# A change to a kernel

A Trainium2 kernel in raw Bass. Each change is traced through the code before it is run; then its result is given, and at the end why.

## The inputs

From the reference program:

~~~python
kernel_name = 'mk_gnn_ffn_d2_gnn_r8_5d7cdc'
~~~

The reference program's inputs, by name, type and shape:

~~~text
x: float32 [1250, 1024]
src: int32 [21250]
dst: int32 [21250]
L0_gnn_W_self0: float32 [1024, 1024]
L0_gnn_W_neigh0: float32 [1024, 1024]
L0_gnn_b0: float32 [1024]
L0_gnn_W_self1: float32 [1024, 1024]
L0_gnn_W_neigh1: float32 [1024, 1024]
L0_gnn_b1: float32 [1024]
L0_ffn_G1_R: float32 [1, 32, 4, 32]
L0_ffn_G2_R: float32 [4, 16, 1, 16]
L0_ffn_G1_I: float32 [1, 32, 4, 32]
L0_ffn_G2_I: float32 [4, 16, 1, 16]
L0_ffn_bias_real: float32 [512]
L0_ffn_bias_imag: float32 [512]
L1_gnn_W: float32 [1024, 1024]
L1_gnn_a: float32 [1, 2048]
L1_ffn_norm_weight: float32 [1024]
L1_ffn_router_weight: float32 [8, 1024]
L1_ffn_gate_up_weight: float32 [8, 704, 1024]
L1_ffn_down_weight: float32 [8, 1024, 352]
L1_ffn_residual_alpha: float32 []
~~~

## The kernel

This version passes the check below. Parts that the changes do not touch are left out, as marked.

~~~python
import numpy as np
import concourse.bass as bass
from concourse import mybir
from contextlib import ExitStack
F32 = mybir.dt.float32
F32R = mybir.dt.float32r
ALU = mybir.AluOpType
ACT = mybir.ActivationFunctionType
AX = mybir.AxisListType
N, P, D = 1250, 125, 1024
T, K, H = N // P, D // 128, D // 2
BASE = 16512
# ... lines 13 to 16 left out
WH_AT = RAW_AT + W_BYTES
WL_AT = WH_AT + W_BYTES
GH_AT = WL_AT + W_BYTES
GL_AT = GH_AT + G_BYTES
# ... lines 21 to 56 left out
class Dense:
    SLOTS = Consts.SLOTS
    UNFOLDED = 3
    def __init__(self, nc, const, ctx, weights, wh, wl, gh, gl, counts, scores):
        self.nc, self.const, self.weights = nc, const, weights
        self.wh, self.wl, self.gh, self.gl, self.scores = wh, wl, gh, gl, scores
# ... lines 63 to 66 left out
        local = Map(nc, RAW_AT, "dense")
# ... lines 68 to 75 left out
        local = Map(nc, self.unfold_at, "dense")
# ... lines 77 to 79 left out
        local = Map(nc, LOCAL_AT, "dense")
# ... lines 81 to 91 left out
        local = Map(nc, GL_AT, "dense_ffn")
        local.at = GL_AT + G_BYTES - 6 * 4 * D
# ... lines 94 to 99 left out
class WeightSlices:
    def __init__(self, nc, d, name, index, before):
        sem = lambda s: nc.alloc_semaphore(f"{name}_{s}")
        self.d, self.index, self.before = d, index, before
        self.next_unfolded = index + 1 == d.UNFOLDED
        self.high, self.low, self.used = sem("w_high"), sem("w_low"), sem("w_used")
    def convert(self, act, k):
# ... lines 107 to 112 left out
        act.activation(d.wh[:, k, :], d.raw[:, n % d.SLOTS, :], ACT.Copy).then_inc(self.high, 1)
# ... lines 114 to 120 left out
    def split(self, dve, k):
        d, n = self.d, self.index * K + k
        dve.wait_ge(self.high, k + 1)
        dve.tensor_tensor(d.wl[:, k, :], d.raw[:, n % d.SLOTS, :], d.wh[:, k, :].bitcast(F32), ALU.subtract).then_inc(self.low, 1)
class Aggregate:
    def __init__(self, nc, d, name, index, before, xt_in, counts_by_src, counts_loaded, bias, residual, out):
        sem = lambda s: nc.alloc_semaphore(f"{name}_{s}")
        self.d, self.before, self.after = d, before, None
# ... lines 129 to 259 left out
    def vector(self, dve):
        for k in range(K - 1):
            self.w.split(dve, k)
        if self.before is not None:
            self.before.vector_tail(dve)
        self.w.split(dve, K - 1)
# ... lines 266 to 274 left out
    def tensor(self, pe):
# ... lines 276 to 291 left out
        def slice_of(u, j, k):
            cols = slice(j * H, (j + 1) * H)
            xt = d.xt[1]
            pe.matmul(d.own[u][j][0:P, :], xt[:, 0, k, :], d.wh[:, k, cols], start=k == 0, stop=False)
            pe.matmul(d.own[u][j][0:P, :], xt[:, 0, k, :], d.wl[:, k, cols], start=False, stop=False)
            return pe.matmul(d.own[u][j][0:P, :], xt[:, 1, k, :], d.wh[:, k, cols], start=False, stop=k == K - 1)
# ... lines 298 to 311 left out
        def own_last():
            pe.wait_ge(self.xt_loaded, 16 * T)
            for k in range(K):
                if k == K // 2:
                    self.after.turn(pe, 0, 0, 0)
# ... lines 317 to 335 left out
class Project:
    def __init__(self, nc, d, name, index, before, rows, result, normalize=False, relu=False, xt_out=None,
                 bias=None, out=None, score_w=None, counts_ahead=None, unfold=None):
        sem = lambda s: nc.alloc_semaphore(f"{name}_{s}")
        self.d, self.before, self.after = d, before, None
        before.after = self
# ... lines 342 to 362 left out
        if result != "split":
# ... lines 364 to 469 left out
    def unfold_all(self, pool):
# ... lines 471 to 473 left out
        local = Map(self.d.nc, self.d.unfold_at, "unfold")
# ... lines 475 to 490 left out
        with pool.Fori(0, KT) as k:
            done = [0]
            def then(ins):
                done[0] += 1
                ins.then_inc(self.unfold_step, 1)
                pool.wait_ge(self.unfold_step, steps * k + done[0])
            pool.wait_ge(self.unfold_stored, 64 * k)
            for part in range(2):
                for b in range(2):
                    bs = slice(b * HB, (b + 1) * HB)
                    cols = slice(b * HB * E, (b + 1) * HB * E)
                    then(pool.tensor_tensor(terms[:, :, :, :],
                                            first[:, part, bass.ds(k, 1), :, bs].rearrange("p o c b -> p (o c) b").unsqueeze(3).broadcast_to([128, C, HB, E]),
                                            second[:, part, :, :].unsqueeze(2).broadcast_to([128, C, HB, E]), ALU.mult))
# ... lines 505 to 507 left out
            then(pool.tensor_tensor(minus[:, :], zero[:, :].broadcast_to([128, H]), w_part[1][:, :], ALU.subtract))
            pool.tensor_tensor(taken[:, :], zero[:, :], zero[:, :], ALU.add)
            for src, i, j in ((w_part[0], 0, 0), (w_part[0], 1, 1), (w_part[1], 0, 1), (minus, 1, 0)):
                pool.dma_start(w_out[bass.ds(k * 128 + i * H, 128), j * H:(j + 1) * H], src[:, :]).then_inc(self.unfold_stored, 16)
# ... lines 512 to 564 left out
    def stats_of(self, dve, t, u, pair):
        d = self.d
        dve.wait_ge(self.x_loaded[u], LANDED * (pair + 1))
        if not self.normalize:
            return
        for j in range(2):
            dve.bn_stats(d.stats[u][:, 6 * j:6 * j + 6], d.x[u][:, j * H:(j + 1) * H]).then_inc(self.stats_ready, 1)
        dve.wait_ge(self.stats_ready, 2 * t + 2)
        dve.memset(d.waits[:, :], 0.0)
        dve.bn_aggr(d.moments[u][:, :], d.stats[u][:, :]).then_inc(self.moments_ready, 1)
    def apply(self, dve, t, u):
        d = self.d
        if not self.normalize:
            return
        dve.wait_ge(self.rstd_ready, t + 1)
        if self.result == "residual":
            if isinstance(t, int) and t == 0:
                dve.wait_ge(self.before.agg_ready, 2 * T)
            else:
                dve.wait_ge(self.turned_ready, t)
        dve.tensor_scalar(self.xn_of(u)[:, :], d.x[u][:, :], d.moments[u][:, 0:1], d.rstd[u][:, 0:1],
                          ALU.subtract, ALU.mult).then_inc(self.xn_ready, 1)
    def prepare_first(self, dve):
        self.stats_of(dve, 0, 0, 0)
        self.apply(dve, 0, 0)
    def turn_low(self, dve, t, u):
        d = self.d
        for r in range(2):
            dve.wait_ge(self.xt_high, 2 * t + r + 1)
            low, high = d.xt[u][:, 1, 4 * r:4 * r + 4, :], d.xt[u][:, 0, 4 * r:4 * r + 4, :].bitcast(F32)
            if self.relu:
                ins = dve.scalar_tensor_tensor(low, d.turned[r], 0.0, high, ALU.max, ALU.subtract)
            else:
                ins = dve.tensor_tensor(low, d.turned[r], high, ALU.subtract)
        ins.then_inc(self.xt_low, 1)
    def result_of(self, dve, t, u, pair):
        d = self.d
        for j in range(2):
# ... lines 603 to 609 left out
            else:
                dve.wait_ge(self.acc_high, 2 * t + j + 1)
                if self.result == "scores":
                    for c in range(2):
                        dve.wait_ge(self.scored, 4 * t)
                        dve.tensor_tensor_reduce(d.products[j][:, c, :], d.own[u][j][0:P, :], d.att_row[:, c, cols],
                                                 1.0, 0.0, ALU.mult, ALU.add,
# ... lines 617 to 619 left out
                dve.tensor_tensor(low, d.own[u][j][0:P, :], high.bitcast(F32), ALU.subtract).then_inc(self.acc_free, 1)
# ... lines 621 to 624 left out
    def vector(self, dve):
        for k in range(K // 2):
            self.w.split(dve, k)
        self.turn_low(dve, 0, 0)
        self.w.split(dve, 4)
        self.w.split(dve, 5)
        self.stats_of(dve, 1, 1, 0)
        self.w.split(dve, 6)
        self.apply(dve, 1, 1)
        self.w.split(dve, 7)
# ... lines 635 to 638 left out
        with dve.Fori(0, T // 2 - 1) as pair:
            for u in range(2):
                self.stats_of(dve, pair * 2 + (u + 2), u, pair + 1)
                self.apply(dve, pair * 2 + (u + 2), u)
# ... lines 643 to 651 left out
    def turn(self, pe, t, u, pair):
        d = self.d
        if self.normalize:
            pe.wait_ge(self.xn_ready, t + 1)
        else:
            pe.wait_ge(self.x_loaded[u], LANDED * (pair + 1))
        if isinstance(t, int) and t == 0:
            self.before.turned_free(pe)
        else:
            pe.wait_ge(self.xt_low, t)
        for k in range(K):
            ins = pe.transpose(d.turned[k // 4][:, k % 4, :], self.xn_of(u)[:, k * 128:(k + 1) * 128], d.ident)
            if k == K - 1:
                ins.then_inc(self.turned_ready, 1)
    def tensor(self, pe):
        d = self.d
        def slice_of(u, j, k):
            cols = slice(j * H, (j + 1) * H)
            pe.matmul(d.own[u][j][0:P, :], d.xt[u][:, 0, k, :], d.wh[:, k, cols], start=k == 0, stop=False)
            pe.matmul(d.own[u][j][0:P, :], d.xt[u][:, 0, k, :], d.wl[:, k, cols], start=False, stop=False)
            return pe.matmul(d.own[u][j][0:P, :], d.xt[u][:, 1, k, :], d.wh[:, k, cols], start=False, stop=k == K - 1)
        def first_products():
            self.before.banks_free(pe, 0)
            pe.wait_ge(self.xt_low, 1)
            for k in range(K):
                if k == K - 2:
                    self.turn(pe, 1, 1, 0)
# ... lines 679 to 691 left out
        def products_last():
            pe.wait_ge(self.y_ready if self.result == "residual" else self.acc_free, 2 * T - 4)
            pe.wait_ge(self.xt_low, T)
            for k in range(K):
                if k == K // 2 and isinstance(self.after, Project):
                    self.after.turn(pe, 0, 0, 0)
# ... lines 698 to 706 left out
        self.turn(pe, 2, 0, 1)
        products(1, 1, 1, True)
        with pe.Fori(1, T // 2 - 1) as pair:
            for u in range(2):
                t = pair * 2 + u
                products(t, u, 0, False)
                self.turn(pe, t + 1, 1 - u, pair + u)
                products(t, u, 1, False)
        products(T - 2, 0, 0, False)
        self.turn(pe, T - 1, 1, T // 2 - 1)
# ... lines 717 to 722 left out
def dense_phase(nc, const, wh, wl, gh, gl, counts, scores, counts_loaded, xt0, xt1, counts_by_src, stored_rows, stored_counts, x, h0, x1, x2,
                w_self0, w_neigh1, w_self1, w_ffn, att_w, bias0, bias1, train1, train2, ffn_bias, att_a):
    with ExitStack() as ctx:
        d = Dense(nc, const, ctx, [w_self0, w_neigh1, w_self1, w_ffn, att_w], wh, wl, gh, gl, counts, scores)
        self0 = Aggregate(nc, d, "self0", 0, None, xt0, counts_by_src, counts_loaded[0], bias0, None, h0)
        self0.stored_rows, self0.stored_counts = stored_rows, stored_counts
        neigh1 = Project(nc, d, "neigh1", 1, self0, h0, "split", relu=True, xt_out=xt1,
# ... lines 730 to 759 left out
CHUNKS = 168
STEP = 4
RING = 16
COLUMNS = CHUNKS + STEP
NONE = 2047
CLOSE = 8
WINDOW = 50
WINDOWS = N // WINDOW
WQ = WINDOW * T
WINDOW_SLOT = [0, 1, 0, 1, 2]
def count_project_phase(nc, name, const, edges_dst_chunks, edges_src_cols, edges_dst_cols, first_w, next_w, rows, xt_out,
                        wh, wl, gh, gl, counts_by_src, counts_by_dst, counts_ahead):
# ... lines 772 to 776 left out
    with ExitStack() as ctx:
        ps = lambda s, shape: ctx.enter_context(nc.psum_tensor(f"{name}_{s}", shape, F32))
        local = Map(nc, RAW_AT, name)
        hot_row = local("hot_row", [128, RING, WQ], F16)
        hot_column = local("hot_column", [128, RING, P + 3], F16)
        local.at = max(local.at, RAW_AT + 4 * D * (const.SLOTS + 1))
        by_dst_last = Map(nc, local.at, name)("by_dst_last", [P, N])
        row_in = [local(f"row_in{i}", [128, COLUMNS]) for i in range(3)]
        iota = local("iota", [128, WQ], F16)
        base = local("base", [128, WINDOWS])
        row_no = local("row_no", [128, COLUMNS])
        column_no = local("column_no", [128, COLUMNS])
        bounds = local("bounds", [1, WINDOWS], I32)
# ... lines 790 to 794 left out
        stats = [local(f"stats{u}", [P, 12]) for u in range(2)]
        moments = [local(f"moments{u}", [P, 2]) for u in range(2)]
        rstd = [local(f"rstd{u}", [P, 1]) for u in range(2)]
        by_dst = local("by_dst", [P, N])
        assert local.at <= WH_AT, local.at
        local = Map(nc, LOCAL_AT, name)
        xt = [local(f"xt{u}", [128, 2, K, P], F32R) for u in range(2)]
        by_src = [local(f"by_src{u}", [P, T, P], F32R) for u in range(2)]
        assert local.at <= HANDED_AT, local.at
        row_nine = 9 * DG * 4 + -(9 * DG * 4) % 32
        x = [Map(nc, at + row_nine, name)(f"x{u}", [P, D]) for u, at in enumerate((GL_AT, GH_AT))]
        assert row_nine + 4 * D <= G_BYTES
        local = Map(nc, GH_AT, name)
        iota_i = local("iota_i", [128, WQ], I32)
        base_i = local("base_i", [128, WINDOWS], I32)
        chunks_i = local("chunks_i", [CHUNKS // 2, 2, EDGE_TILE], I32)
# ... lines 811 to 819 stand in the diff
        below_last, after_first = local("below_last", [WINDOWS, CHUNKS]), local("after_first", [WINDOWS, CHUNKS])
        node_i = local("node_i", [WINDOWS, 2], I32)
        node = local("node", [WINDOWS, 2])
        begun, inside = local("begun", [WINDOWS, CHUNKS]), local("inside", [WINDOWS, CHUNKS])
        first_of, last_of = local("first_of", [WINDOWS, CHUNKS]), local("last_of", [WINDOWS, CHUNKS])
        first, after, last, packed = (local(s, [WINDOWS, 1]) for s in ("first", "after", "last", "packed"))
        assert local.at <= GH_AT + row_nine, local.at
        w_raw = Map(nc, GL_AT, name)("w_raw", [128, K, D])
        ident = const.ident
        counted = [ps(f"counted{b}", [128, 512]) for b in range(2)]
        acc = [ps(f"acc{j}", [128, 512]) for j in range(2)]
        turned = [ps(f"turned{r}", [128, 4, P]) for r in range(2)]
        count_turned = [ps(f"count_turned{b}", [128, 512]) for b in range(2)]
        made = sem("made")
        const_made = sem("const_made")
        consts = sem("consts")
# ... lines 836 to 843 left out
        packed_up = sem("packed_up")
        bounds_ready = sem("bounds_ready")
# ... lines 846 to 868 left out
        w_high = sem("w_high")
        w_low = sem("w_low")
# ... lines 871 to 880 left out
        def window_of(eng, v, q):
            w = eng.value_load(bounds[0:1, bass.ds(q * 5 + v, 1)], min_val=256, max_val=CHUNKS * 256 + CHUNKS - 1)
# ... lines 883 to 885 left out
        def _(sp):
            def load_x(t, u):
                move_rows(sp, x[u][:, :], node_rows(rows, t), x_loaded[u])
# ... lines 889 to 892 left out
            def store_by_dst(t):
                sp.wait_ge(by_dst_ready, 3 * t + 3)
                move_rows(sp, counts_by_dst[:, :, bass.ds(t, 1), :].rearrange("t d o s -> d (t o) s"),
                          (by_dst_last if fixed(t) and t == T - 1 else by_dst)[:, :].rearrange("d (t s) -> d t s", s=P), dst_stored)
            def step(t, u, q):
                sp.wait_ge(xt_low, t + 1)
                sp.dma_start(xt_out[bass.ds(t, 1), :, :, :, :].rearrange("o p a k n -> (o p) a k n"),
                             xt[u][:, :, :, :].bitcast(F32)).then_inc(xt_stored[u], 16)
                if not fixed(t) or t + 2 < T:
                    sp.wait_ge(turned_ready, t + 1)
                    load_x(t + 2, u)
                if not (fixed(t) and t == 0):
                    store_by_dst(t - 1)
                if fixed(t) and t == T - 1:
                    sp.wait_ge(src_stored[0], LANDED * (T // 2 - 1))
# ... lines 908 to 917 stand in the diff
        def _(pool):
            pool.iota(const.square[:, :], pattern=[[1, 128]], base=0, channel_multiplier=-1).then_inc(const_made, 1)
            pool.memset(const.power[:, :], -0.5).then_inc(const_made, 1)
            pool.memset(const.eps[:, :], 1e-5).then_inc(const_made, 1)
            pool.iota(below_last_i[:, :], pattern=[[1, 2], [2, CHUNKS // 2]], base=1 - CHUNKS, channel_multiplier=0).then_inc(made, 1)
            pool.iota(after_first_i[:, :], pattern=[[1, 2], [2, CHUNKS // 2]], base=1, channel_multiplier=0).then_inc(made, 1)
            pool.iota(node_i[:, :], pattern=[[WINDOW, 2]], base=0, channel_multiplier=WINDOW).then_inc(made, 1)
            pool.iota(iota_i[:, :], pattern=[[1, WQ]], base=0, channel_multiplier=0).then_inc(made, 1)
            pool.iota(base_i[:, :], pattern=[[WQ, WINDOWS]], base=0, channel_multiplier=0).then_inc(made, 1)
            pool.wait_ge(const_made, 3)
            def rstd_of(t, u):
                pool.wait_ge(moments_ready, t + 1)
                pool.tensor_tensor(rstd[u][:, :], moments[u][:, 1:2], const.eps[:, :], ALU.add).then_inc(var_eps, 1)
                pool.wait_ge(var_eps, t + 1)
                pool.tensor_tensor(rstd[u][:, :], rstd[u][:, :], const.power[:, :], ALU.pow).then_inc(rstd_ready, 1)
# ... lines 933 to 947 left out
        def _(act):
            def turn(t, u, q):
                act.wait_ge(turned_ready, t + 1)
                if not (fixed(t) and t < 2):
                    act.wait_ge(acc_ready, 2 * t - 2)
                    act.wait_ge(xt_stored[u], 16 * q)
                for r in range(2):
                    act.activation(xt[u][:, 0, 4 * r:4 * r + 4, :], turned[r][:, :, :], ACT.Copy).then_inc(xt_high, 1)
            def evict(v, q):
                act.wait_ge(counted_ready, q * 5 + (v + 1))
                for n, (u, d0, at, dn) in enumerate(PARTS[v]):
# ... lines 959 to 961 left out
                    ins = act.activation(by_src[u][:, :, d0:d0 + dn],
                                         counted[v % 2][0:P, at * T:(at + dn) * T].rearrange("b (d a) -> b a d", a=T), ACT.Copy)
# ... lines 964 to 978 left out
            def step(t, u, q):
# ... lines 980 to 982 left out
                if not before:
                    high(t, 0)
                    turn(t + 1, 1, 0)
# ... lines 986 to 988 left out
                elif u == 0:
# ... lines 990 to 992 left out
                    turn(t + 1, 1, q)
# ... lines 994 to 998 left out
                else:
# ... lines 1000 to 1002 left out
                    if more:
                        turn(t + 1, 0, q + 1)
# ... lines 1005 to 1016 left out
            for i in range(W_PARTS):
                ks = slice(i * K // W_PARTS, (i + 1) * K // W_PARTS)
                act.dma_start(w_raw[:, ks, :], parts[:, ks, :]).then_inc(w_loaded[i], 16)
            for k in range(K):
                if k % (K // W_PARTS) == 0:
                    act.wait_ge(w_loaded[k * W_PARTS // K], 16)
                if k == K // 2:
                    turn(0, 0, 0)
                act.activation(wh[:, k, :], w_raw[:, k, :], ACT.Copy).then_inc(w_high, 1)
            tiles(act, step)
        @block.vector
        def _(dve):
            n = [0]
            def then(ins, wait=True):
                n[0] += 1
                ins.then_inc(step_done, 1)
                if wait:
                    dve.wait_ge(step_done, n[0])
            done = dve.alloc_register(f"{name}_hot_made")
            dve.reg_mov(done, 0)
            def stats_of(t, u, q):
                dve.wait_ge(x_loaded[u], LANDED * (q + 1))
                for j in range(2):
                    dve.bn_stats(stats[u][:, 6 * j:6 * j + 6], x[u][:, j * H:(j + 1) * H]).then_inc(stats_ready, 1)
                dve.wait_ge(stats_ready, 2 * t + 2)
                dve.memset(waits[:, :], 0.0)
                dve.bn_aggr(moments[u][:, :], stats[u][:, :]).then_inc(moments_ready, 1)
            def apply(t, u):
                dve.wait_ge(rstd_ready, t + 1)
                dve.tensor_scalar(x[u][:, :], x[u][:, :], moments[u][:, 0:1], rstd[u][:, 0:1],
                                  ALU.subtract, ALU.mult).then_inc(xn_ready, 1)
            def turn(t, u):
                for r in range(2):
                    dve.wait_ge(xt_high, 2 * t + r + 1)
                    ins = dve.tensor_tensor(xt[u][:, 1, 4 * r:4 * r + 4, :], turned[r][:, :, :],
                                            xt[u][:, 0, 4 * r:4 * r + 4, :].bitcast(F32), ALU.subtract)
                ins.then_inc(xt_low, 1)
            def low(t, j):
                dve.wait_ge(acc_high, 2 * t + j + 1)
                part = lambda g: g[0:P, bass.ds(t, 1), j * H:(j + 1) * H].rearrange("p o n -> p (o n)")
                dve.tensor_tensor(part(gl), acc[j][0:P, :], part(gh).bitcast(F32), ALU.subtract).then_inc(acc_free, 1)
            def rows_in(v, w):
                dve.tensor_scalar(row_in[WINDOW_SLOT[v]][:, :], row_no[:, :], base[:, bass.ds(w, 1)], None,
                                  ALU.subtract).then_inc(row_in_ready, 1)
            def hots(v, q):
# ... lines 1062 to 1064 left out
                rows_of = row_in[WINDOW_SLOT[v]]
                with dve.Fori(begin, end, STEP) as c:
# ... lines 1067 to 1069 left out
                    of_column, of_row = column_no[:, bass.ds(c, STEP)], rows_of[:, bass.ds(c, STEP)]
# ... lines 1071 to 1074 left out
                if not fixed(w) or w + 1 < WINDOWS:
                    rows_in((v + 1) % 5, w + 1)
            def step(t, u, q):
                more = not fixed(t) or t + 1 < T
                ahead = not fixed(t) or t + 2 < T
                if u == 0:
                    hots(1, q)
                else:
                    hots(4, q)
                low(t, 0)
                if more:
                    turn(t + 1, 1 - u)
                if u == 0:
                    hots(2, q)
                if ahead:
                    stats_of(t + 2, u, q + 1)
                if u == 0:
                    hots(3, q)
                elif more:
                    hots(0, q + 1)
                low(t, 1)
# ... lines 1096 to 1101 stand in the diff
            dve.wait_ge(chunks_loaded, 16)
            then(dve.tensor_copy(chunks_f[:, :, :], chunks_i[:, :, :]))
            dve.tensor_reduce(least[:, :], chunks_f[:, :, :], AX.X, ALU.min).then_inc(ends_ready, 1)
            dve.tensor_reduce(most[:, :], chunks_f[:, :, :], AX.X, ALU.max).then_inc(ends_ready, 1)
            dve.wait_ge(made, 5)
            then(dve.tensor_copy(below_last[:, :], below_last_i[:, :]), False)
            then(dve.tensor_copy(after_first[:, :], after_first_i[:, :]), False)
# ... lines 1109 to 1114 stand in the diff
            then(dve.tensor_scalar(begun[:, :], least_row[:, :], node[:, 1:2], None, ALU.is_lt))
            then(dve.scalar_tensor_tensor(inside[:, :], most_row[:, :], node[:, 0:1], begun[:, :], ALU.is_ge, ALU.mult))
            then(dve.tensor_tensor(first_of[:, :], below_last[:, :], inside[:, :], ALU.mult), False)
            then(dve.tensor_tensor(last_of[:, :], after_first[:, :], inside[:, :], ALU.mult))
            then(dve.tensor_reduce(first[:, :], first_of[:, :], AX.X, ALU.min), False)
            then(dve.tensor_reduce(last[:, :], last_of[:, :], AX.X, ALU.max))
            then(dve.tensor_scalar(first[:, :], first[:, :], float(CHUNKS - 1), None, ALU.add))
            then(dve.tensor_scalar(after[:, :], first[:, :], 1.0, None, ALU.add))
# ... lines 1123 to 1152 stand in the diff
            hots(0, 0)
            tiles(dve, step)
            dve.wait_ge(deg_ready, T)
            dve.tensor_scalar(const.dinv[:, :], const.dinv[:, :], 1.0, None, ALU.max).then_inc(consts, 1)
            dve.wait_ge(consts, 3)
            dve.reciprocal(const.dinv[:, :], const.dinv[:, :]).then_inc(deg_ready, 1)
        @block.tensor
        def _(pe):
            pe.wait_ge(consts, 2)
            pe.sem_inc(hot_free, RING)
            done = pe.alloc_register(f"{name}_hot_used")
            pe.reg_mov(done, 0)
            def turn(t, u):
                pe.wait_ge(xn_ready, t + 1)
                pe.wait_ge(xt_low, t)
                for k in range(K):
                    ins = pe.transpose(turned[k // 4][:, k % 4, :], x[u][:, k * 128:(k + 1) * 128], ident[0:P, 0:P])
                ins.then_inc(turned_ready, 1)
            def count(v, q):
                begin, end = window_of(pe, v, q)
                bank = counted[v % 2]
# ... lines 1174 to 1195 left out
            def products(t, u, j, ks=range(K)):
# ... lines 1197 to 1200 left out
                for k in ks:
                    if fixed(t) and t == 0 and j == 0:
                        pe.wait_ge(w_low, k + 1)
                    pe.matmul(acc[j][0:P, :], xt[u][:, 0, k, :], wh[:, k, cols], start=k == 0, stop=False)
                    pe.matmul(acc[j][0:P, :], xt[u][:, 0, k, :], wl[:, k, cols], start=False, stop=False)
                    ins = pe.matmul(acc[j][0:P, :], xt[u][:, 1, k, :], wh[:, k, cols], start=False, stop=k == K - 1)
                if ks[-1] == K - 1:
                    ins.then_inc(acc_ready, 1)
            def step(t, u, q):
# ... lines 1210 to 1212 left out
                if not before:
                    products(t, u, 0)
                    turn(t + 1, 1)
# ... lines 1216 to 1218 left out
                elif u == 0:
# ... lines 1220 to 1222 left out
                    turn(t + 1, 1)
# ... lines 1224 to 1228 left out
                else:
# ... lines 1230 to 1232 left out
                    if more:
                        turn(t + 1, 0)
# ... lines 1235 to 1246 left out
            for b, end in enumerate((least, most)):
                for h in range(2):
                    cols = slice(h * CHUNKS // 2, (h + 1) * CHUNKS // 2)
                    pe.matmul(count_turned[b][0:WINDOWS, cols], end[:, h:h + 1].broadcast_to([CHUNKS // 2, WINDOWS]),
                              ident[0:CHUNKS // 2, 0:CHUNKS // 2], start=True, stop=True).then_inc(ends_up, 1)
            pe.wait_ge(packed_ready, 1)
            pe.matmul(counted[1][0:1, 0:WINDOWS], packed[:, :], ident[0:WINDOWS, 0:WINDOWS], start=True, stop=True).then_inc(packed_up, 1)
            turn(0, 0)
            pe.wait_ge(bounds_ready, 1)
# ... lines 1256 to 1264 left out
def attention_phase(nc, name, rows, counts_by_dst, scores, norm_w, router_t, gh, gl, base, tokens, logits):
# ... lines 1266 to 1271 left out
    with ExitStack() as ctx:
        ps = lambda s, shape: ctx.enter_context(nc.psum_tensor(f"{name}_{s}", shape, F32))
        local = Map(nc, RAW_AT, name)
# ... lines 1275 to 1286 left out
        local = Map(nc, LOCAL_AT, name)
# ... lines 1288 to 1354 left out
        def _(sp):
# ... lines 1356 to 1359 left out
            def load_x(t, u):
                move_rows(sp, x[u][:, :], node_rows(rows, t), x_loaded[u])
# ... lines 1362 to 1370 left out
            def finish(t, u, q):
# ... lines 1372 to 1374 left out
                if not fixed(t) or t + 2 < T:
                    sp.wait_ge(base_stored[u], LANDED * q + LANDED)
                    load_x(t + 2, u)
            for t in range(2):
                load_counts(t, t)
                load_x(t, t)
# ... lines 1381 to 1391 left out
        def _(pool):
# ... lines 1393 to 1406 left out
            def step(t, u, q):
                done = [0]
                def then(ins):
                    done[0] += 1
                    ins.then_inc(pool_step, 1)
                    pool.wait_ge(pool_step, 8 * t + done[0])
# ... lines 1413 to 1421 left out
                then(pool.tensor_tensor(meansq[u][:, :], var, rstd[u][:, :], ALU.mult))
                then(pool.tensor_tensor(meansq[u][:, :], meansq[u][:, :], rstd[u][:, :], ALU.mult))
                then(pool.tensor_tensor(meansq[u][:, :], meansq[u][:, :], eps_rms[:, :], ALU.add))
                then(pool.tensor_tensor(rrms[u][:, :], meansq[u][:, :], power[:, :], ALU.pow))
                pool.tensor_tensor(both[u][:, :], rstd[u][:, :], rrms[u][:, :], ALU.mult).then_inc(both_ready, 1)
                then(pool.tensor_tensor(base_scale[u][:, :], rstd[u][:, :], one[:, :], ALU.add))
                then(pool.tensor_tensor(mean_part[u][:, :], mean, rstd[u][:, :], ALU.mult))
                pool.tensor_tensor(base_bias[u][:, :], zero[:, :], mean_part[u][:, :], ALU.subtract).then_inc(bias_ready, 1)
# ... lines 1430 to 1433 left out
        def _(act):
# ... lines 1435 to 1446 left out
            def turn(t):
                act.wait_ge(turned_ready, t + 1)
                act.wait_ge(logit_ready, t)
                for r in range(2):
                    ins = act.activation(token_t[:, 4 * r:4 * r + 4, :], turned[r], ACT.Copy)
                ins.then_inc(token_t_ready, 1)
# ... lines 1453 to 1475 left out
            def step(t, u, q):
# ... lines 1477 to 1480 left out
                if not (fixed(t) and t < 2):
                    turn(t - 2)
# ... lines 1483 to 1498 left out
            turn(T - 2)
# ... lines 1500 to 1502 left out
            turn(T - 1)
            logit(T - 1)
        @block.vector
        def _(dve):
# ... lines 1507 to 1509 left out
            def edge_leaky(t, u):
                dve.wait_ge(z_ready, t + 1)
                dve.wait_ge(weight_ready, t)
                dve.scalar_tensor_tensor(e[:, :, :], z[u][:, :, :], 0.1, z[u][:, :, :], ALU.mult, ALU.max).then_inc(leaky_ready, 1)
            def edge_weight(t, u, q):
# ... lines 1515 to 1517 left out
                dve.scalar_tensor_tensor(weight[:, :, :], e[:, :, :], LARGEST, counts[u][:, :, :], ALU.min, ALU.mult).then_inc(weight_ready, 1)
            def edge_low(t, u):
                dve.wait_ge(ph_ready, t + 1)
                dve.tensor_tensor(pl[u][:, :, :], weight[:, :, :], ph[u][:, :, :].bitcast(F32), ALU.subtract).then_inc(pl_ready, 1)
            def step(t, u, q):
# ... lines 1523 to 1546 left out
                dve.scalar_tensor_tensor(token[u][:, :], x[u][:, :], moments[u][:, 0:1], nw_row[:, :],
                                         ALU.subtract, ALU.mult).then_inc(centred_ready, 1)
# ... lines 1549 to 1557 left out
        def _(pe):
# ... lines 1559 to 1579 left out
            def turn(t, u):
                pe.wait_ge(token_ready, t + 1)
                pe.wait_ge(token_t_ready, t)
                pe.wait_ge(logit_read, t)
                for k in range(K):
                    ins = pe.transpose(turned[k // 4][:, k % 4, :], token[u][:, k * 128:(k + 1) * 128], ident[:, :])
                ins.then_inc(turned_ready, 1)
# ... lines 1587 to 1591 left out
            def step(t, u, q):
                third(t, u, 0)
                if not (fixed(t) and t < 2):
                    turn(t - 2, u)
# ... lines 1596 to 1601 left out
            for t in range(T - 2, T):
                turn(t, t % 2)
# ... lines 1604 to 1641 left out
def route_phase(nc, name, buffers, logits, alpha, gate_up_t, down_t):
    sem = lambda s: nc.alloc_semaphore(f"{name}_{s}")
    E = EXPERTS
    with ExitStack() as ctx:
        ps = lambda s, shape: ctx.enter_context(nc.psum_tensor(f"{name}_{s}", shape, F32))
        local = Map(nc, buffers.place.at, name)
# ... lines 1648 to 1713 left out
        w_high = sem("w_high")
        def split_low(eng, pieces):
            for p in pieces:
                ups, downs = PIECES[p]
                eng.wait_ge(w_high, p + 1)
                if ups:
                    ks = slice(*ups)
                    eng.tensor_tensor(buffers.up_w[:, 0, 1, ks, :], buffers.up_raw[:, ks, :],
                                      buffers.up_w[:, 0, 0, ks, :].bitcast(F32), ALU.subtract)
                for d in downs:
                    eng.tensor_tensor(buffers.down_w[:, 0, 1, d, :], buffers.down_raw[:, d, :],
                                      buffers.down_w[:, 0, 0, d, :].bitcast(F32), ALU.subtract)
        block = ctx.enter_context(nc.Block())
        @block.sync
        def _(sp):
            sp.dma_start(lg[:, :, :], logits).then_inc(loaded, 16)
            sp.dma_start(scale[:, :], alpha.broadcast_to([P, 1])).then_inc(scale_loaded, 16)
            for p in range(4):
                buffers.load_piece(sp, gate_up_t, down_t, 0, p, raw_loaded[p])
        @block.gpsimd
        def _(pool):
            pool.iota(first_slot_i[:, :], pattern=[[BLOCK, SLOT_BLOCKS + 1]], base=0, channel_multiplier=0).then_inc(made, 1)
            pool.iota(expert_i[:, :, :], pattern=[[0, T], [1, E]], base=0, channel_multiplier=0).then_inc(made, 1)
            pool.iota(node_i[:, :], pattern=[[P, T]], base=0, channel_multiplier=1).then_inc(made, 1)
            pool.iota(square[:, :], pattern=[[1, P]], base=0, channel_multiplier=-1).then_inc(made, 1)
            pool.iota(steps_i[:, :, :], pattern=[[0, E], [BLOCK, T - 1]], base=BLOCK, channel_multiplier=0).then_inc(made, 1)
            pool.iota(block_i[:, :, :], pattern=[[1, BLOCKS], [0, E]], base=0, channel_multiplier=0).then_inc(made, 1)
            pool.iota(sign_i[:, :, :], pattern=[[0, E // 2], [2, 2]], base=-1, channel_multiplier=0).then_inc(made, 1)
# ... lines 1742 to 1748 stand in the diff
            act.activation(lg[:, :, :], lg[:, :, :], ACT.Exp).then_inc(expd, 1)
            act.wait_ge(down_cleared, 1)
            for p, (ups, downs) in enumerate(PIECES):
                act.wait_ge(raw_loaded[p], 16 * PIECE_LOADS[p])
                if ups:
                    ins = act.activation(buffers.up_w[:, 0, 0, slice(*ups), :], buffers.up_raw[:, slice(*ups), :], ACT.Copy)
                for d in downs:
                    ins = act.activation(buffers.down_w[:, 0, 0, d, :], buffers.down_raw[:, d, :], ACT.Copy)
                ins.then_inc(w_high, 1)
        @block.tensor
        def _(pe):
            pe.wait_ge(both_ready, 1)
            rhs = both[:, :, :].rearrange("p t e -> p (t e)")
            pe.matmul(place_ps[0:P, :], below[:, :], rhs, start=True, stop=True).then_inc(placed, 1)
            pe.matmul(count_ps[0:P, :], ones[:, :], rhs, start=True, stop=True).then_inc(placed, 1)
# ... lines 1764 to 1768 left out
        def _(dve):
            n = [0]
            def then(ins, wait=True):
                n[0] += 1
                ins.then_inc(step, 1)
                if wait:
                    dve.wait_ge(step, n[0])
# ... lines 1776 to 1789 left out
            dve.tensor_tensor(lg[:, :, :], lg[:, :, :], tte(peak[:, :, :]), ALU.subtract).then_inc(peak_ready, 1)
# ... lines 1791 to 1793 left out
            then(dve.tensor_tensor(lg[:, :, :], lg[:, :, :], tte(total[:, :, :]), ALU.mult))
# ... lines 1795 to 1800 left out
            then(dve.tensor_tensor(weight[:, :, :], top[:, :, 0:TOP], wsum[:, :, :].broadcast_to([P, T, TOP]), ALU.mult))
            then(dve.tensor_scalar(weight[:, :, :], weight[:, :, :], scale[:, 0:1], None, ALU.mult), False)
# ... lines 1803 to 1822 left out
            then(dve.tensor_scalar(offset[:, :], first[:, 0:E], float(BLOCK), None, ALU.mult))
            then(dve.tensor_tensor(place[:, :, :], place[:, :, :], offset[:, :].unsqueeze(1).broadcast_to([P, T, E]), ALU.add))
            for j in range(TOP):
                then(dve.tensor_tensor(at[j][:, :, :], place[:, :, :], hot[j][:, :, :], ALU.mult), j == TOP - 1)
# ... lines 1827 to 1830 left out
            then(dve.tensor_tensor(reached[:, :, :], flat.unsqueeze(2).broadcast_to(S), first_slot[:, :].unsqueeze(1).broadcast_to(S), ALU.is_ge))
            then(dve.tensor_reduce(past[:, :], reached[:, :, :], AX.X, ALU.add))
            then(dve.tensor_scalar(past[:, :], past[:, :], -float(BLOCK), float(BLOCK), ALU.mult, ALU.add))
# ... lines 1834 to 1836 left out
            then(dve.tensor_tensor(filled[:, :, :], reached[:, :, 0:SLOT_BLOCKS], reached[:, :, 1:], ALU.subtract))
            nodes = node_two[:, :, :].rearrange("p t j -> p (t j)")
            then(dve.tensor_tensor(spare_row[:, :], nodes, in_block[:, :], ALU.subtract))
            then(dve.tensor_scalar(spare_row[:, :], spare_row[:, :], float(N), None, ALU.subtract))
            shares = weight[:, :, :].rearrange("p t j -> p (t j)")
            for a, part in enumerate((nodes, spare_row[:, :], shares)):
                dve.tensor_tensor(token_block[:, :, a, :], filled[:, :, :],
                                  part.unsqueeze(2).broadcast_to([P, T * TOP, SLOT_BLOCKS]), ALU.mult).then_inc(map_ready, 1)
            then(dve.tensor_copy(block_f[:, :, :], block_i[:, :, :]))
            then(dve.tensor_tensor(begun[:, :, :], block_f[:, :, :], first[0:1, 0:E].unsqueeze(1).broadcast_to([1, BLOCKS, E]), ALU.is_ge))
            then(dve.memset(plan[:, :], 0.0))
            then(dve.tensor_reduce(plan[:, AT_EXPERT:AT_EXPERT + BLOCKS], begun[:, :, :], AX.X, ALU.add))
            then(dve.tensor_copy(sign[:, :], sign_i[:, :, :].rearrange("p a b -> p (a b)")))
            then(dve.memset(sign[:, 0:1], 0.0))
            then(dve.tensor_tensor(signed[:, :, :], begun[:, :, :], sign[:, :].unsqueeze(1).broadcast_to([1, BLOCKS, E]), ALU.mult))
            then(dve.tensor_reduce(plan[:, AT_SIDE + 1:AT_SIDE + 1 + BLOCKS], signed[:, :, :], AX.X, ALU.add))
# ... lines 1853 to 1864 stand in the diff
    with ExitStack() as ctx:
        ps = lambda s, shape: ctx.enter_context(nc.psum_tensor(f"{name}_{s}", shape, F32))
        local = buffers.place
        up_w, down_w, up_raw, down_raw, plan = buffers.up_w, buffers.down_w, buffers.up_raw, buffers.down_raw, buffers.plan
        xt = local("xt", [128, 2, K, BLOCK], F32R)
        gate = local("gate", [BLOCK, HID])
        hidden = local("hidden", [BLOCK, HK * 128])
        ht = local("ht", [128, 2, HK, BLOCK], F32R)
        y = local("y", [BLOCK, D])
        index = buffers.index
        index_now = local("index_now", [128, 1], I32)
        row_now = local("row_now", [128, 1], I32)
        waits = local("waits", [128, 2])
        zeros = local("zeros", [128, 256])
        ident = local("ident", [128, 128])
        square = local("square", [128, 128], I32)
# ... lines 1881 to 1891 left out
        w_high = sem("w_high")
# ... lines 1893 to 1955 left out
        def _(act):
            def split(e, side, p):
                ups, downs = PIECES[p]
                act.wait_ge(raw_loaded[p], 16 * PIECE_LOADS[p] * e)
                if ups:
                    ins = act.activation(up_w[:, side, 0, slice(*ups), :], up_raw[:, slice(*ups), :], ACT.Copy)
                for d in downs:
                    ins = act.activation(down_w[:, side, 0, d, :], down_raw[:, d, :], ACT.Copy)
                ins.then_inc(w_high, 1)
# ... lines 1965 to 1988 left out
            def expert(e, side, last):
                mine = act.value_load(plan[0:1, bass.ds(AT_COUNT + e, 1)], min_val=1, max_val=T)
                with act.Fori(0, mine) as b:
                    def spare(n):
                        if not last:
                            with act.If(b == 0):
                                split(e + 1, 1 - side, n)
                            if n == 0:
                                with act.If(b == 1):
                                    split(e + 1, 1 - side, 3)
                    one_block(act.snap(count), spare)
                    act.reg_add(count, count, 1)
                if not last:
                    with act.If(mine <= 1):
                        split(e + 1, 1 - side, 3)
# ... lines 2004 to 2014 left out
        def _(dve):
            def split(e, side, p):
                ups, downs = PIECES[p]
                dve.wait_ge(w_high, 4 * e + (p - 3))
                if ups:
                    ks = slice(*ups)
                    ins = dve.tensor_tensor(up_w[:, side, 1, ks, :], up_raw[:, ks, :], up_w[:, side, 0, ks, :].bitcast(F32), ALU.subtract)
                for d in downs:
                    ins = dve.tensor_tensor(down_w[:, side, 1, d, :], down_raw[:, d, :], down_w[:, side, 0, d, :].bitcast(F32), ALU.subtract)
                ins.then_inc(w_ready, 1)
            def xt_part(i):
                dve.wait_ge(xt_high, i + 1)
                for r in range(2):
                    ins = dve.tensor_tensor(xt[:, 1, 4 * r:4 * r + 4, :], turned[r][:, :, :],
                                            xt[:, 0, 4 * r:4 * r + 4, :].bitcast(F32), ALU.subtract)
                ins.then_inc(xt_ready, 1)
            def one_block(i, spare):
# ... lines 2032 to 2034 left out
                dve.tensor_tensor(hidden[:, 0:HID], up_ps[:, :], gate[:, :], ALU.mult).then_inc(hidden_ready, 1)
# ... lines 2036 to 2039 left out
                dve.tensor_tensor(ht[:, 1, :, :], ht_ps[:, :, :], ht[:, 0, :, :].bitcast(F32), ALU.subtract).then_inc(ht_ready, 1)
                spare(2)
            def expert(e, side, last):
                mine = dve.value_load(plan[0:1, bass.ds(AT_COUNT + e, 1)], min_val=1, max_val=T)
                with dve.Fori(0, mine) as b:
                    def spare(n):
                        if not last:
                            with dve.If(b == 0):
                                split(e + 1, 1 - side, n)
                            if n == 0:
                                with dve.If(b == 1):
                                    split(e + 1, 1 - side, 3)
                    one_block(dve.snap(count), spare)
                    dve.reg_add(count, count, 1)
                if not last:
                    with dve.If(mine <= 1):
                        split(e + 1, 1 - side, 3)
# ... lines 2057 to 2071 left out
        def _(pe):
            def turn_x(i):
                pe.wait_ge(gathered, 16 * i + 16)
                def turn(side):
                    for k in range(K):
                        ins = pe.transpose(turned[k // 4][:, k % 4, :], x[:, side, k * 128:(k + 1) * 128], ident[:, :])
                    ins.then_inc(x_turned, 1)
                if isinstance(i, int):
                    turn(i & 1)
                else:
                    for side in range(2):
                        with pe.If((i & 1) == side):
                            turn(side)
# ... lines 2085 to 2124 left out
def gnn_ffn_gnn_moe_kernel(nc, x, edges_src_cols, edges_dst_cols, edges_dst_chunks, w_self0, w_neigh0, bias0,
# ... lines 2126 to 2139 left out
    wh = place("wh", [128, K, D], F32R, WH_AT)
    wl = place("wl", [128, K, D], F32R, WL_AT)
# ... lines 2142 to 2149 left out
    before = nc.snapshot_sems()
    const = Consts(nc)
    stored_rows, stored_counts = count_project_phase(
        nc, "neigh0", const, edges_dst_chunks, edges_src_cols, edges_dst_cols, w_neigh0, w_self0, x, xt0, wh, wl, gh, gl,
        counts_by_src, counts_by_dst, (counts, counts_by_src, counts_loaded[0][0]))
    dense_phase(nc, const, wh, wl, gh, gl, counts, scores, counts_loaded, xt0, xt1, counts_by_src, stored_rows, stored_counts, x, h0, x1, x2,
                w_self0, w_neigh1, w_self1, w_ffn, att_w, bias0, bias1, train1, train2, ffn_bias, att_a)
    clear_semaphores(before)
    before = nc.snapshot_sems()
# ... lines 2159 to 2166 left out
def _layout(inputs):
    a = {k: np.asarray(v) for k, v in inputs.items()}
    pad = np.full(COLUMNS * EDGE_TILE - a["src"].shape[0], NONE, a["src"].dtype)
    src = np.concatenate([a["src"], pad])
    dst = np.concatenate([a["dst"], pad])
    cols = lambda e: e.reshape(COLUMNS, EDGE_TILE).T
# ... lines 2173 to 2175 left out
    return dict(
        x=a["x"], edges_src_cols=cols(src), edges_dst_cols=cols(dst), edges_dst_chunks=dst[:CHUNKS * EDGE_TILE].reshape(CHUNKS // 2, 2, EDGE_TILE),
# ... lines 2178 to 2202 left out
~~~

## The check

Each version is built for the chip and then run in the instruction-level simulator with its race detector on. The run must end, and the outputs must be finite and agree with the reference within bounds. A version can fail by a data race, a semaphore race, a deadlock, NaN or inf, wrong values, a read of memory that it has not written, or a refusal by the build. The simulator fills memory that was never written with NaN and refuses most reads of bytes that still belong to an earlier tile.

## Change 1, to the kernel above

~~~diff
--- before.py
+++ after.py
@@ -811,9 +811,6 @@
         src_i = local("src_i", [128, COLUMNS], I32)
         dst_i = local("dst_i", [128, COLUMNS], I32)
         chunks_f = local("chunks_f", [CHUNKS // 2, 2, EDGE_TILE])
-        src = local("src", [128, COLUMNS])
-        dst = local("dst", [128, COLUMNS])
-        tile_no = [local(f"tile_no{i}", [128, COLUMNS]) for i in range(2)]
         least, most = local("least", [CHUNKS // 2, 2]), local("most", [CHUNKS // 2, 2])
         least_row, most_row = local("least_row", [WINDOWS, CHUNKS]), local("most_row", [WINDOWS, CHUNKS])
         below_last_i, after_first_i = local("below_last_i", [WINDOWS, CHUNKS], I32), local("after_first_i", [WINDOWS, CHUNKS], I32)
@@ -908,10 +905,10 @@
                     load_counts(sp, *counts_ahead, 0)
                 store_by_src(t, u, q)
             sp.dma_start(chunks_i[:, :, :], edges_dst_chunks).then_inc(chunks_loaded, 16)
+            load_x(0, 0)
             sp.dma_start(src_i[:, :], edges_src_cols).then_inc(cols_loaded, 16)
             sp.dma_start(dst_i[:, :], edges_dst_cols).then_inc(cols_loaded, 16)
-            for t in range(2):
-                load_x(t, t)
+            load_x(1, 1)
             tiles(sp, step)
             store_by_dst(T - 1)
         @block.gpsimd
@@ -1096,6 +1093,9 @@
                 if ahead:
                     apply(t + 2, u)
             need = lambda count: dve.wait_ge(step_done, count)
+            def split(k):
+                dve.wait_ge(w_high, k + 1)
+                dve.tensor_tensor(wl[:, k, :], w_raw[:, k, :], wh[:, k, :].bitcast(F32), ALU.subtract).then_inc(w_low, 1)
             dve.wait_ge(const_made, 1)
             dve.tensor_scalar(ident[:, :], const.square[:, :], 0.0, None, ALU.is_equal).then_inc(consts, 1)
             dve.memset(zeros[:, :], 0.0).then_inc(consts, 1)
@@ -1109,6 +1109,7 @@
             then(dve.tensor_copy(node[:, :], node_i[:, :]), False)
             then(dve.tensor_copy(iota[:, :], iota_i[:, :]), False)
             then(dve.tensor_copy(base[:, :], base_i[:, :]), False)
+            stats_of(0, 0, 0)
             dve.wait_ge(ends_up, 4)
             then(dve.tensor_copy(least_row[:, :], count_turned[0][0:WINDOWS, 0:CHUNKS]), False)
             then(dve.tensor_copy(most_row[:, :], count_turned[1][0:WINDOWS, 0:CHUNKS]))
@@ -1123,30 +1124,29 @@
             then(dve.tensor_tensor(last[:, :], last[:, :], after[:, :], ALU.max))
             dve.scalar_tensor_tensor(packed[:, :], last[:, :], 256.0, first[:, :], ALU.mult, ALU.add).then_inc(packed_ready, 1)
             dve.wait_ge(cols_loaded, 32)
-            then(dve.tensor_copy(src[:, :], src_i[:, :]), False)
-            then(dve.tensor_copy(dst[:, :], dst_i[:, :]))
-            then(dve.tensor_scalar(tile_no[1][:, :], src[:, :], float(P), None, ALU.is_ge))
-            for k in range(2, T):
-                then(dve.scalar_tensor_tensor(tile_no[k % 2][:, :], src[:, :], float(k * P), tile_no[1 - k % 2][:, :], ALU.is_ge, ALU.add))
-            last_tile = tile_no[(T - 1) % 2]
-            then(dve.scalar_tensor_tensor(column_no[:, :], last_tile[:, :], -float(P), src[:, :], ALU.mult, ALU.add), False)
-            then(dve.scalar_tensor_tensor(row_no[:, :], dst[:, :], float(T), last_tile[:, :], ALU.mult, ALU.add), False)
-            def split(k):
-                dve.wait_ge(w_high, k + 1)
-                dve.tensor_tensor(wl[:, k, :], w_raw[:, k, :], wh[:, k, :].bitcast(F32), ALU.subtract).then_inc(w_low, 1)
-            stats_of(0, 0, 0)
+            then(dve.tensor_copy(column_no[:, :], src_i[:, :]), False)
+            then(dve.tensor_copy(row_no[:, :], dst_i[:, :]))
+            apply(0, 0)
             dve.wait_ge(packed_up, 1)
             dve.tensor_copy(bounds[:, :], counted[1][0:1, 0:WINDOWS]).then_inc(bounds_ready, 1)
             split(0)
             split(1)
-            apply(0, 0)
-            stats_of(1, 1, 0)
+            turn(0, 0)
             split(2)
             split(3)
-            turn(0, 0)
+            stats_of(1, 1, 0)
+            split(4)
+            split(5)
             apply(1, 1)
-            for k in range(4, K):
-                split(k)
+            split(6)
+            split(7)
+            tile_no = row_in[1:3]
+            then(dve.tensor_scalar(tile_no[1][:, :], column_no[:, :], float(P), None, ALU.is_ge))
+            for k in range(2, T):
+                then(dve.scalar_tensor_tensor(tile_no[k % 2][:, :], column_no[:, :], float(k * P), tile_no[1 - k % 2][:, :], ALU.is_ge, ALU.add))
+            last_tile = tile_no[(T - 1) % 2]
+            then(dve.scalar_tensor_tensor(column_no[:, :], last_tile[:, :], -float(P), column_no[:, :], ALU.mult, ALU.add), False)
+            then(dve.scalar_tensor_tensor(row_no[:, :], row_no[:, :], float(T), last_tile[:, :], ALU.mult, ALU.add), False)
             need(n[0])
             dve.wait_ge(bounds_ready, 1)
             rows_in(0, 0)
@@ -1742,7 +1742,6 @@
             pool.memset(ones[:, :], 1.0).then_inc(made, 1)
             pool.iota(place_no_i[:, :], pattern=[[1, 128]], base=0, channel_multiplier=0).then_inc(made, 1)
             pool.iota(spare_i[:, :], pattern=[[0, 1]], base=N, channel_multiplier=1).then_inc(made, 1)
-            split_low(pool, (0, 1, 3))
         @block.scalar
         def _(act):
             act.wait_ge(peak_ready, 1)
@@ -1853,12 +1852,13 @@
             then(dve.tensor_copy(plan[:, AT_COUNT:AT_COUNT + E], blocks[0:1, :]))
             then(dve.tensor_copy(plan[:, AT_TOTAL:AT_TOTAL + 1], first[0:1, E:E + 1]))
             then(dve.tensor_copy(plan_i[:, :], plan[:, :]), False)
+            split_low(dve, (0, 1))
             dve.wait_ge(mapped, 1)
             then(dve.tensor_copy(buffers.index[:, :], index_ps[:, 0, :]), False)
             last = SLOT_BLOCKS - 1
             then(dve.tensor_scalar(buffers.row[:, 1:], index_ps[:, 1, 0:last], spare[:, 0:1], None, ALU.add), False)
             then(dve.tensor_copy(buffers.share[:, 1:], index_ps[:, 2, 0:last]), False)
-            split_low(dve, (2,))
+            split_low(dve, (2, 3))
 def expert_phase(nc, name, buffers, tokens, gate_up_t, down_t, out):
     sem = lambda s: nc.alloc_semaphore(f"{name}_{s}")
     E, KU, W2 = EXPERTS, K, 2 * HID
~~~

### Trace

1. The hunks, in order.
 - Hunk 1 removes `src`, `dst` and the two `tile_no` tiles from the GH map. `chunks_f` still follows `dst_i`; `least` and everything after it move down by 4 × 704 bytes.
 - Hunk 2 moves `load_x(0, 0)` ahead of the `src_i` and `dst_i` loads on SP.
 - Hunk 3 moves the definition of `split` up, with the same body.
 - Hunk 4 places `stats_of(0, 0, 0)` before `dve.wait_ge(ends_up, 4)`.
 - Hunk 5 copies the indices straight into `column_no` and `row_no`, reorders apply, turn, split and stats, puts the tile-number chain after `split(7)` in `row_in[1:3]`, and updates `column_no` and `row_no` in place.
 - Hunk 6 removes `split_low(pool, (0, 1, 3))`.
 - Hunk 7 gives DVE pieces 0 and 1 before `mapped`, and 2 and 3 at the end.

2. Hunk 1: can the smaller map collide with anything? The region only shrinks, so the assert against `GH_AT + row_nine` still holds and `x[1]` does not move. The map aliases `gh`, whose row 0 is written by ACT's `high(0, 0)`. Its first bytes are `iota_i` 2000, `base_i` 100, `chunks_i` 2·128·4 = 1024 (taking EDGE_TILE as 128), then `src_i` 688 and `dst_i` 688. Row 0 can therefore cover `src_i`, so the last reads there matter; step 4 takes them up. No printed line still uses the removed tiles; `tile_no` is rebound before its use.

3. Hunk 2: SP issues `chunks_i`, x0, `src_i`, `dst_i`, x1. Each has its own semaphore: `chunks_loaded`, `x_loaded[0]`, `cols_loaded` (both index loads, waited for at 32, the full sum), `x_loaded[1]`. No count can be met by another DMA's increments. x0 sits at `GL_AT + row_nine`, outside the GH map, and its address is unchanged.

4. Does anything read the GH scratch after `high(0, 0)` may overwrite it? ACT's high part needs `products(0, 0, 0)`, and those wait `pe.wait_ge(w_low, k + 1)` up to 8. The eighth `w_low` is `split(7)`. In the new order the tile chain comes after `split(7)`, so any access in it to GH bytes under row 0 would race. The chain reads `column_no` and writes `row_in[2]` and `row_in[1]`, then updates `column_no` and `row_no`; all lie in the RAW map. The readers of `src_i` and `dst_i` are the two copies, and the second one waits `step_done`, before `split(0)`. The `iota_i`, `base_i` and `node_i` copies and the min/max chain come before `packed_ready`. PE reads `packed` before `packed_up`, which DVE waits for before `split(0)`. The early copies of `src_i` and `dst_i`, with a chain that touches only the RAW map, are what closes this question.

5. The tile chain by hand, T = 10. `tile_no[0]` is `row_in[1]`, `tile_no[1]` is `row_in[2]`. The first instruction writes `row_in[2]` from `column_no`, whose copy was waited for. k = 2 writes `row_in[1]` and reads `row_in[2]`; k = 3 writes `row_in[2]` and reads `row_in[1]`; k = 9 writes `row_in[2]`. `last_tile` is `tile_no[9 % 2]`, which is `row_in[2]`. Each link uses `then` with its wait, which covers the same-engine read-after-write that the Trainium skill's VectorE page calls unsafe without a semaphore.

6. In-place updates: `column_no = last_tile * -125 + column_no` reads and writes the same elements at the same step. The skill warns of operands that partially overlap; here they coincide exactly. The next instruction reads `row_no` and `last_tile` only, so the missing wait between them exposes nothing. Source 130 gives tile 1 and column 5; padding 2047 gives tile 9 and column 922, as before. `row_no` becomes `dst * 10 + tile`, the old formula. The int32 to fp32 conversion stays in `tensor_copy`.

7. Can `rows_in` overwrite a live `tile_no`? `need(n[0])` waits for every counted instruction, both in-place updates included, and then `rows_in(0, 0)` writes `row_in[0]`. Window 1 goes to slot 1 within `hots(0, 0)`, and window 4 to slot 2 later still. Nothing wrote `row_in` earlier.

8. Hunk 4: `stats_of(0, 0, 0)` waits `x_loaded[0]`, an SP load with no printed dependency on DVE. PE's four matmuls do not need the statistics. The chain `stats_ready` 2, then `bn_aggr`, then `moments_ready` 1 is intact, and the later call for t = 1 waits 4.

9. Deadlock across hunk 5.
 - DVE: `apply(0, 0)` waits `rstd_ready` 1; Pool makes it from `moments_ready` 1, already given. `xn_ready` becomes 1.
 - PE: after `packed_ready` it does the packed matmul (`packed_up` 1), then `turn(0, 0)` on `xn_ready` 1 with `xt_low` 0, then waits `bounds_ready`. DVE meets `packed_up` and copies `bounds`.
 - ACT: k = 0 to 3 give `w_high` 4, then `turn(0, 0, 0)` waits `turned_ready` 1, which PE gives without the splits.
 - DVE: `split(0)`, `split(1)`, then `turn(0, 0)` waits `xt_high` 1 and 2. ACT has no wait on DVE there. Splits 2 and 3 follow, then stats of tile 1, splits 4 and 5 (ACT has resumed), `apply(1, 1)`, splits 6 and 7.
 - PE's `turn(1, 1)` needs `xn_ready` 2 and `xt_low` 1, both reached.
 No cycle appears. Pool's lines 933 to 947 are left out, but the order of the two statistics and applies is the same as before.

10. PSUM around the earlier `turn(0, 0)`. DVE reads `turned[r]` only after `xt_high` r + 1, when ACT has finished that bank. PE rewrites `turned` only after `xt_low` 1, on the second subtraction, and DVE completes in order. The `bounds` copy reads `counted[1]`, while PE may be transposing into `turned`, a separate tensor. PE's counting into that bank comes after `bounds_ready`.

11. Could x tile 1's data be touched wrongly? `stats_of(1, 1, 0)` reads x1 after `x_loaded[1]`; `apply(1, 1)` needs `rstd_ready` 2, which follows its moments. `x[0]` is reloaded only after `turned_ready` 1. This holds.

12. Hunks 6 and 7: each piece is still split exactly once: 0, 1, 2, 3, with `w_high` waits of 1 to 4 from ACT in that order. Does ACT need something DVE does after the first split? ACT waits `peak_ready`, printed early on DVE, then `down_cleared`. The producer of `down_cleared` is on left-out lines, but every DVE line from `plan_i` to the end is printed and none gives it, so it is not behind the new split. PE's `mapped` depends on `map_ready`, given before. The raw loads come from SP without waits shown.

13. Is the operand form legal on DVE, and is the end ordered? Piece 2 already used the same `tensor_tensor`, all SBUF, from partition 0. ACT's concurrent writes go to other pieces' high halves. The removed Pool call carried no increment, so no wait loses its source. `plan_i`, issued without a wait, shares no bytes with the split. `mapped` still precedes the reads of `index_ps`.

14. Weighing: the riskiest new access is the tile chain running after `w_low` 8, when `gh` may already be overwriting the scratch. It is closed by `tile_no = row_in[1:3]` and the early copies into `column_no` and `row_no`, with `need(n[0])` guarding the reuse. Left-out Pool and ACT lines leave a small doubt. The forecast is that the version passes.

Verdict before the run: it passes the check (chance of passing: 91 in 100).

### Result

The version passed the check.

## Why change 1 passed

A near version failed with a data race:

~~~text
RaceCondition: Single-core race (core 0)
WRITE(gh_51) without proper synchronization with prior op READ(neigh0_src_i_94) which is DVE instruction #44, but this WRITE is only synchronized with DVE instructions through #43.
Prior Instruction I-724 : DVE TensorCopy wait:S[neigh0_cols_loaded]>=32 out=[dt.float32@neigh0_src_97_set:[[172, 128], [1, 172]]] in=[dt.int32@neigh0_src_i_94_set:[[172, 128], [1, 172]]]  update:S[neigh0_step_done]++1
Current Instruction I-409 : ACT Activation wait:S[neigh0_acc_ready]>=2 out=[dt.float32r@gh_51_set+512:[[10260, 125], [1, 512]]] in=[dt.float32@neigh0_acc1_set:[[512, 125], [1, 512]], 0, 1, 0] func=ActivationFunctionType.Copy  update:S[neigh0_acc_high]++1
~~~

From that version to this one (the hunks that bear on the fault; one other is left out):

~~~diff
--- before.py
+++ after.py
@@ -812,7 +812,4 @@
         dst_i = local("dst_i", [128, COLUMNS], I32)
         chunks_f = local("chunks_f", [CHUNKS // 2, 2, EDGE_TILE])
-        src = local("src", [128, COLUMNS])
-        dst = local("dst", [128, COLUMNS])
-        tile_no = [local(f"tile_no{i}", [128, COLUMNS]) for i in range(2)]
         least, most = local("least", [CHUNKS // 2, 2]), local("most", [CHUNKS // 2, 2])
         least_row, most_row = local("least_row", [WINDOWS, CHUNKS]), local("most_row", [WINDOWS, CHUNKS])
@@ -1127,4 +1124,7 @@
             then(dve.tensor_tensor(last[:, :], last[:, :], after[:, :], ALU.max))
             dve.scalar_tensor_tensor(packed[:, :], last[:, :], 256.0, first[:, :], ALU.mult, ALU.add).then_inc(packed_ready, 1)
+            dve.wait_ge(cols_loaded, 32)
+            then(dve.tensor_copy(column_no[:, :], src_i[:, :]), False)
+            then(dve.tensor_copy(row_no[:, :], dst_i[:, :]))
             apply(0, 0)
             dve.wait_ge(packed_up, 1)
@@ -1132,20 +1132,20 @@
             split(0)
             split(1)
-            stats_of(1, 1, 0)
             turn(0, 0)
             split(2)
             split(3)
+            stats_of(1, 1, 0)
+            split(4)
+            split(5)
             apply(1, 1)
-            for k in range(4, K):
-                split(k)
-            dve.wait_ge(cols_loaded, 32)
-            then(dve.tensor_copy(src[:, :], src_i[:, :]), False)
-            then(dve.tensor_copy(dst[:, :], dst_i[:, :]))
-            then(dve.tensor_scalar(tile_no[1][:, :], src[:, :], float(P), None, ALU.is_ge))
+            split(6)
+            split(7)
+            tile_no = row_in[1:3]
+            then(dve.tensor_scalar(tile_no[1][:, :], column_no[:, :], float(P), None, ALU.is_ge))
             for k in range(2, T):
-                then(dve.scalar_tensor_tensor(tile_no[k % 2][:, :], src[:, :], float(k * P), tile_no[1 - k % 2][:, :], ALU.is_ge, ALU.add))
+                then(dve.scalar_tensor_tensor(tile_no[k % 2][:, :], column_no[:, :], float(k * P), tile_no[1 - k % 2][:, :], ALU.is_ge, ALU.add))
             last_tile = tile_no[(T - 1) % 2]
-            then(dve.scalar_tensor_tensor(column_no[:, :], last_tile[:, :], -float(P), src[:, :], ALU.mult, ALU.add), False)
-            then(dve.scalar_tensor_tensor(row_no[:, :], dst[:, :], float(T), last_tile[:, :], ALU.mult, ALU.add), False)
+            then(dve.scalar_tensor_tensor(column_no[:, :], last_tile[:, :], -float(P), column_no[:, :], ALU.mult, ALU.add), False)
+            then(dve.scalar_tensor_tensor(row_no[:, :], row_no[:, :], float(T), last_tile[:, :], ALU.mult, ALU.add), False)
             need(n[0])
             dve.wait_ge(bounds_ready, 1)
~~~

The riskiest place is the reuse of the GH scratch. `src_i` and `dst_i` lie in the map at `GH_AT`, and ACT later writes `gh` over those bytes.

The last printed link from DVE to that ACT write is `pe.wait_ge(w_low, k + 1)`, which reaches 8 with `split(7)`. The products then give `acc_ready`, on which the ACT write waits. With this link, DVE reads of the scratch bytes that this write covers must therefore be issued before `split(7)`.

The near version issued `dve.wait_ge(cols_loaded, 32)` and the copy of `src_i` after the splits. The message names that pair: ACT I-409 writes `gh_51`, while the `src_i` read is DVE #44 and the write is ordered only through #43, likely `split(7)`.

Here `then(dve.tensor_copy(row_no[:, :], dst_i[:, :]))` waits for both copies before `split(0)`. The rest of the chain still runs after `split(7)`, but it uses `column_no`, `row_no` and `tile_no = row_in[1:3]`, all in the RAW map. `need(n[0])` completes it before `rows_in(0, 0)`. Removing the old GH tiles takes away the other late accesses.

The ordering rule comes from the code and the message. The pass covers the simulator; a chip run is not run.

The trace in hindsight. The forecast was right. Step 4 decided it: `w_low` 8 comes from `split(7)`, and the index copies complete earlier; step 5 put the chain in `row_in`.

Step 2 says of `gh` "whose row 0 is written by ACT's `high(0, 0)`". That is likely false for half the row: the message's write is `gh_51_set+512` for 512 elements, waiting `acc_ready` >= 2. This is bytes 2048 to 4095, the half over `src_i`, which starts near 2000 + 100 + 1024 = 3124. The ordering argument still holds.

The pass settles the doubt about left-out lines in steps 9 and 12 for this simulator run. Those steps and the body of `high` rested on left-out lines.

To carry over. When a change moves work past the last increment that releases aliased scratch, list every later access and check that its operands lie outside that scratch or that their reads have completed first.
